# A change to a kernel

A Trainium2 kernel in raw Bass for eight cores. Each change is traced through the code before it is run; then its result is given, and at the end why.

## The inputs

From the reference program:

~~~python
kernel_name = 'mk_prb_d1_jaxref_4096_1995b4'
~~~

The reference program's inputs, by name, type and shape, before any split over the cores:

~~~text
L0_attn_x: float32 [1, 8192, 4096]
L0_attn_Wq: float32 [4096, 4096]
L0_attn_bq: float32 [4096]
L0_attn_Wk: float32 [4096, 4096]
L0_attn_bk: float32 [4096]
L0_attn_Wv: float32 [4096, 4096]
L0_attn_bv: float32 [4096]
L0_attn_bias_weight: float32 [16, 3]
L0_ffn_weight: float32 [4096, 4096]
~~~

## The kernel

This version passes the check below. Parts that the changes do not touch are left out, as marked.

~~~python
import contextlib
import math
import numpy as np
import ml_dtypes
import concourse.bass as bass
import concourse.mybir as mybir
F32 = mybir.dt.float32
BF16 = mybir.dt.bfloat16
A = mybir.AluOpType
AX = mybir.AxisListType.X
ACT = mybir.ActivationFunctionType
BF = ml_dtypes.bfloat16
L = 8192
DM = 4096
FS = 512
HD = 256
NM = 16
KCH = 32
NG = 8
NS = 16
MCN = 64
EPS = 1e-5
MAGIC = 12582912.0
KB = 1024
LA = 2
WSLOT = 12
TM = 3
# ... lines 28 to 57 left out
def build():
# ... lines 59 to 66 left out
    d_wf = nc.dram_tensor("wf", [DM, DM], F32, kind="ExternalInput").ap()
# ... lines 68 to 79 left out
    d_rows = nc.dram_tensor("rows_scr", [3, L], F32, kind="Internal").ap()
# ... lines 81 to 84 left out
    def at(name, shape, dtype, off):
        end = off + int(np.prod(shape[1:])) * mybir.dt.size(dtype)
        assert end <= ARENA_PP, (name, end)
        return nc.alloc_sbuf_tensor_at(name, shape, dtype, offset=base + off)
    RA, RB, RC, RD, RE, RF = (0, 32 * KB, 64 * KB + 256, 96 * KB + 256, 128 * KB + 256, 160 * KB + 256)
    RG = RF + 32 * KB
    wkT = at("wkT", [128, KCH, FS], BF16, RA)
    wqT = at("wqT", [128, KCH, FS], BF16, RB)
    wvT = at("wvT", [128, KCH, FS], BF16, RC)
    K_res = at("Kres", [128, 2, L], BF16, RA)
    V_res = at("Vres", [128, MCN, HD + 2], BF16, RB)
    wiT = at("wiT", [128, KCH, FS], BF16, RC)
    xn = [at(f"xn{i}", [128, KCH, 512], BF16, (RD, RE)[i]) for i in range(2)]
    xi = [at(f"xi{i}", [128, KCH, 512], BF16, (RD, RE)[i]) for i in range(2)]
    wqb = [at(f"wqb{i}", [128, 4, 512], BF16, RE + 4 * KB * i) for i in range(8)]
    wkl = [at(f"wkl{i}", [128, 2048], F32, (RE if i < 4 else RB - 32 * KB) + 8 * KB * i) for i in range(8)]
    ring = [at(f"ring{i}", [128, 2048], F32, RF + 8 * KB * i) for i in range(4)]
    ringb = [at(f"ringb{i}", [128, 2048], BF16, RF + 8 * KB * i) for i in range(4)]
    first = [at(f"first{i}", [128, 2048], F32, RC + 8 * KB * i) for i in range(4)]
    firstb = [at(f"firstb{i}", [128, 2048], BF16, RC + 8 * KB * i) for i in range(4)]
    stg = at("stg", [128, 2048], BF16, RG)
# ... lines 106 to 113 stand in the diff
    xs = [at(f"xs{i}", [128, HD], F32, RE + KB * i) for i in range(4)]
    yt = [at(f"yt{i}", [128, FS], F32, RF + 16 * KB + 2 * KB * i) for i in range(4)]
    _pk = [RG + 8 * KB + 256]
    def sb(n, s, d):
        off = _pk[0]
        t = at(n, s, d, off)
        _pk[0] = off + ((int(np.prod(s[1:])) * mybir.dt.size(d) + 31) // 32) * 32
        return t
    bv_bc = sb("bv_bc", [128, FS], F32)
    wfp = sb("wfp", [128, 64], F32)
    ones_f = sb("ones_f", [128, 128], F32)
    wft = sb("wft", [128, 1], F32)
    s_wcol = sb("s_wcol", [128, 1], F32)
    r_wcol = sb("r_wcol", [128, 1], F32)
    rec = sb("rec", [128, 4], F32)
# ... lines 129 to 134 stand in the diff
    sx_all = sb("sx_all", [128, 64], F32)
    rmul = sb("rmul", [128, 64], F32)
    ones_b = sb("ones_b", [128, 128], BF16)
    c_T = sb("c_T", [128, 256], BF16)
    bkT = sb("bkT", [128, 4], F32)
    bqT = sb("bqT", [128, 4], F32)
    bqTb = sb("bqTb", [128, 4], BF16)
    bqe = sb("bqe", [128, 4], F32)
    c_eps = sb("c_eps", [128, 1], F32)
    nmx = sb("nmx", [128, 4, NM], F32)
    nqk = sb("nqk", [128, 2], F32)
    nsr = sb("nsr", [128, 2], F32)
    eb = sb("eb", [128, 1], F32)
    st_bn = sb("st_bn", [128, 48], F32)
    st_mv = sb("st_mv", [128, 8, 2], F32)
# ... lines 150 to 155 stand in the diff
    c_bwT = at("c_bwT", [3, 2], F32, RA + 30 * KB + 768)
    c_A = at("c_A", [2, 64], F32, RA + 31 * KB)
    c_Abf = at("c_Abf", [2, 64], BF16, RA + 31 * KB + 256)
    es = contextlib.ExitStack()
# ... lines 160 to 166 stand in the diff
    s_bqm, s_bqe = sem("BQM"), sem("BQE")
    s_ld = [sem(f"LD{i}") for i in range(4)]
    s_vself, s_aself, s_pself = sem("VSELF"), sem("ASELF"), sem("PSELF")
# ... lines 170 to 178 left out
    s_mean, s_rs = sem("MEANS"), sem("RSTDS")
    s_rowm, s_rowr, s_rowf = sem("MEANROW"), sem("RSTDROW"), sem("RMULROW")
    s_bcm, s_bcr, s_bc2 = sem("MEANBC"), sem("RSTDBC"), sem("FFNBC")
    s_xc, s_sc, s_rm = sem("CENTRED"), sem("SCALED"), sem("RMUL")
    s_fold = sem("FOLD")
# ... lines 184 to 190 stand in the diff
    s_one = sem("VONES")
    s_q2 = [sem(f"Q2LD{i}") for i in range(2)]
    s_sr, s_ex, s_pv, s_ac, s_ae = sem("SCORE"), sem("EXP"), sem("PV"), sem("ACCDONE"), sem("ACCEV")
# ... lines 194 to 206 left out
    tiles = [("tm", 0, g) for g in range(4)]
    tiles += [("wq", 0, g) for g in range(4)]
    tiles += [("wv", 0, g) for g in range(8)]
    tiles += [("tm", m, g) for m in range(1, TM + 1) for g in range(8)]
    def units_of(m):
        if m < 4:
            return range(16 + 5 * (m - 2), 21 + 5 * (m - 2))
        return range(26 + 4 * (m - 4), min(30 + 4 * (m - 4), 4 * NM))
    plan = {}
    for m in range(2, NM):
# ... lines 217 to 226 stand in the diff
    def ring_free(t):
        if t[0] == "tm":
            u = 4 * t[1] + t[2] // 2
            if t[1] >= TM:
                return (s_rg, ranged(u)) if early_range(t[1], t[2] // 2) else (s_bs, 2 * u + t[2] % 2 + 1)
            return (s_xnt[1], u + 1) if t[2] % 2 else (s_tg, 8 * u + 8)
        if t[0] == "fm":
            return s_xc, 8 * (t[1] - TM) + t[2] + 1
# ... lines 235 to 237 left out
    def landed(t):
        if t[0] == "tm" and t[1] == 0 and t[2] >= 4:
# ... lines 240 to 244 left out
    def tm_tile(m, g):
        if m == 0 and g >= 4:
            return first[g - 4], firstb[g - 4]
        n = pos["tm", m, g]
        return ring[n % 4], ringb[n % 4]
# ... lines 250 to 271 stand in the diff
    def ring2_free(t):
        if t[0] == "xi":
            return s_xit, 8 * t[1] + t[2] + 1
        return s_t2, others.index(t) + 1
    flat3 = [("xi", lt, g) for lt in range(1, NS) for g in range(8)]
    pos3 = {t: n for n, t in enumerate(flat3)}
# ... lines 278 to 283 stand in the diff
        return (s_ac, 4 * (s + 1)) if mc == MCN - 1 else (s_pv, 63 * s + mc + 1)
    def tile_src(t):
        kind, m, g = t
        if kind == "fm":
# ... lines 288 to 290 left out
        if kind == "tm":
            r = (4 * m + g // 2) * 128
            return d_x[r:r + 128, (g % 2) * 2048:(g % 2 + 1) * 2048]
        if kind == "wf":
# ... lines 295 to 303 left out
    def sync_prog(e):
        for g in range(4):
            load(e, ("tm", 0, g))
        for g in range(4, 8):
            e.dma_start(out=first[g - 4][:], in_=tile_src(("tm", 0, g))).then_inc(s_tf[g - 4], 16)
# ... lines 309 to 314 left out
        for t in tiles[pos["tm", 1, 0]:]:
# ... lines 316 to 324 left out
        def q_load(s):
            h, lt = divmod(s, NS)
            e.dma_start(out=q2[s % 2][:], in_=d_qscr[h * HD:(h + 1) * HD, lt * 512:(lt + 1) * 512].rearrange(
                "(a p) t -> p a t", p=128)).then_inc(s_q2[s % 2], 16)
        e.wait_ge(s_xc, 8 * (NM - TM))
        e.wait_ge(s_bs, 8 * NM)
# ... lines 331 to 335 left out
        q_load(0)
# ... lines 337 to 340 left out
        for c in range(7):
            v_chunk(0, c)
        for sl in range(4):
# ... lines 344 to 358 stand in the diff
                            e.wait_ge(s_yst[lc], 16 * s)
                        else:
                            e.wait_ge(s_pg, 12 * NM)
                        e.dma_start(out=xs[lc][:], in_=d_xsl[r:r + 128, 0:HD]).then_inc(s_xs[lc], 16)
        for c in range(8):
            i = 15 * MCN + 8 * c + 7
            e.wait_ge(s_sr, i + 1)
# ... lines 366 to 382 left out
        for s in range(NS, 2 * NS):
            lt = s - NS
            e.wait_ge(s_sr, MCN * s)
            if s + 1 < 2 * NS:
                q_load(s + 1)
            for lc in range(4):
                if lt + 1 < NS:
# ... lines 390 to 392 left out
        for lc in range(4):
            e.wait_ge(s_out[lc], 16 * NS)
    def vector_prog(e):
        nv = [0]
        def then_self(inst):
            nv[0] += 1
# ... lines 399 to 404 stand in the diff
        def bilinear():
            e.wait_ge(s_cst, 16 * 7)
            e.wait_ge(s_amm, 1)
            then_self(e.tensor_mul(out=c_A[:], in0=pb[7][0:2, 0:64], in1=c_rc[:]))
            wait_self()
            then_self(e.tensor_add(out=c_A[:], in0=c_A[:], in1=c_dc[:]))
            then_self(e.tensor_copy(out=bqTb[:], in_=bqT[:]))
            wait_self()
            e.tensor_copy(out=c_Abf[:], in_=c_A[:]).then_inc(s_abf, 1)
        def range_half(src, g, last):
            then_self(e.reduce_max(out=mx2[:, g % 2, g // 2:g // 2 + 1], in_=src, axis=AX))
            e.tensor_reduce(out=mn2[:, g % 2, g // 2:g // 2 + 1], in_=src, axis=AX, op=A.min).then_inc(last, 1)
        def moments(m, lc):
            u = 4 * m + lc
            if u:
                e.wait_ge(s_mv, u)
            for h in range(2):
                e.wait_ge(*landed(("tm", m, 2 * lc + h)))
                src = tm_tile(m, 2 * lc + h)[0]
                for i in range(4):
                    j = h * 4 + i
                    inst = e.bn_stats(out=st_bn[:, j * 6:j * 6 + 6], in_=src[:, i * 512:(i + 1) * 512])
                    if i < 3:
                        then_self(inst)
                    else:
                        inst.then_inc(s_bs, 1)
            wait_self()
            e.wait_ge(s_bs, 2 * u + 2)
            if u >= 8:
                e.wait_ge(s_sd, u - 7)
            e.bn_aggr(out=st_mv[:, u % 8, :], in_=st_bn[:]).then_inc(s_mv, 1)
        def means(m, lc):
            u = 4 * m + lc
            e.wait_ge(s_mv, u + 1)
            e.tensor_copy(out=stat[:, m, 1, lc:lc + 1], in_=st_mv[:, u % 8, 0:1]).then_inc(s_mean, 1)
        def rstds(m, lc):
            u = 4 * m + lc
            e.wait_ge(s_sd, u + 1)
            e.reciprocal(out=stat[:, m, 0, lc:lc + 1], in_=st_sd[:, u % 8:u % 8 + 1]).then_inc(s_rs, 1)
        def spread(m, lc):
            if not early_range(m, lc):
                return
            for h in range(2):
                src = tm_tile(m, 2 * lc + h)[0][:]
                then_self(e.reduce_max(out=mx2[:, h, lc:lc + 1], in_=src, axis=AX))
                inst = e.tensor_reduce(out=mn2[:, h, lc:lc + 1], in_=src, axis=AX, op=A.min)
                if h == 0:
                    then_self(inst)
                else:
                    inst.then_inc(s_rg, 1)
            wait_self()
            e.wait_ge(s_rg, ranged(4 * m + lc))
            then_self(e.tensor_max(out=stat[:, m, 2, lc:lc + 1], in0=mx2[:, 0, lc:lc + 1], in1=mx2[:, 1, lc:lc + 1]))
            then_self(e.tensor_tensor(out=stat[:, m, 3, lc:lc + 1], in0=mn2[:, 0, lc:lc + 1],
                                      in1=mn2[:, 1, lc:lc + 1], op=A.min))
        def normed_tokens(m, lc):
            u = 4 * m + lc
            means(m, lc)
            rstds(m, lc)
            e.wait_ge(s_mean, u + 1)
            e.wait_ge(s_rs, u + 1)
            halves = tm_tile(m, 2 * lc), tm_tile(m, 2 * lc + 1)
            for h in range(2):
                if u:
                    e.wait_ge(s_tg, 8 * u - 4 + 4 * h)
                if h:
                    e.wait_ge(s_xnt[0], u + 1)
# ... lines 472 to 482 stand in the diff
        def centre(m, g):
            t = ring[pos["fm", m, g] % 4]
            p, part = g % 2, g // 2
            e.wait_ge(*landed(("fm", m, g)))
            if g == 0:
                e.wait_ge(s_bcm, 16 * (m - TM + 1))
                e.wait_ge(s_pg, 12 * (m - 1))
            e.tensor_tensor(out=xn[m % 2][:, 8 * part:8 * part + 8, 256 * p:256 * p + 256],
                            in0=chunks(t, 256), in1=bc[:, 1:2, 256 * p:256 * p + 256].broadcast_to([128, 8, 256]),
                            op=A.subtract).then_inc(s_xc, 1)
        def scale(m, r):
            n = 12 * m + r
            if r == 0:
# ... lines 496 to 501 stand in the diff
            spread(u // 4, u % 4)
        for lc in range(4):
            moments(0, lc)
            normed_tokens(0, lc)
# ... lines 506 to 511 left out
        def fold_evict(k):
            e.wait_ge(s_fold, k + 1)
# ... lines 514 to 573 stand in the diff
        e.reduce_max(out=nqk[:, 1:2], in_=nmx[:, 2:4, :].rearrange("p a b -> p (a b)"), axis=AX).then_inc(s_nq, 1)
        e.wait_ge(s_nsq, 1)
        then_self(e.tensor_mul(out=eb[:], in0=nsr[:, 0:1], in1=nsr[:, 1:2]))
# ... lines 577 to 579 left out
        def normalise(s):
            h, lt = divmod(s, NS)
            for lc in range(4):
                e.wait_ge(s_ae, 4 * s + lc + 1)
                then_self(e.reciprocal(out=rec[:, lc:lc + 1], in_=accs[:, lc, HD:HD + 1]))
            for lc in range(4):
# ... lines 586 to 589 left out
                e.scalar_tensor_tensor(out=dst, in0=accs[:, lc, 0:HD], scalar=rec[:, lc:lc + 1], in1=dst,
                                       op0=A.mult, op1=A.add).then_inc(s_nrm, 1)
        def stats2_end(s):
            wait_self()
# ... lines 594 to 600 stand in the diff
            then_self(e.tensor_sub(out=tmpa[:], in0=hi, in1=mean))
            then_self(e.tensor_sub(out=tmpb[:], in0=mean, in1=lo))
            wait_self()
            then_self(e.tensor_max(out=tmpa[:], in0=tmpa[:], in1=tmpb[:]))
            wait_self()
            then_self(e.tensor_mul(out=tmpa[:], in0=tmpa[:], in1=rstd))
            wait_self()
            then_self(e.tensor_scalar(out=sx_all[:, cols], in0=tmpa[:], scalar1=1.0 / 127.0, scalar2=1e-8,
                                      op0=A.mult, op1=A.max))
            wait_self()
# ... lines 611 to 616 stand in the diff
        def weight_scale():
            e.wait_ge(s_wfm, 1)
            then_self(e.tensor_scalar_mul(out=s_wcol[:], in0=pb[7][:, 0:1], scalar1=1.0 / (DM * DM)))
            wait_self()
            then_self(e.tensor_scalar_add(out=r_wcol[:], in0=s_wcol[:], scalar1=1e-8))
            wait_self()
            then_self(e.reciprocal(out=r_wcol[:], in_=r_wcol[:]))
            wait_self()
        def wi_group(t, g):
            then_self(e.tensor_scalar(out=t, in0=t, scalar1=r_wcol[:], scalar2=1.0,
                                      op0=A.mult, op1=A.min))
            wait_self()
            then_self(e.tensor_scalar(out=t, in0=t, scalar1=-1.0, scalar2=MAGIC, op0=A.max, op1=A.add))
            wait_self()
            e.tensor_scalar(out=wiT[:, 4 * g:4 * g + 4, :], in0=t, scalar1=MAGIC, scalar2=None,
                            op0=A.subtract).then_inc(s_t2, 1)
        def xi_tile(t, lt, g):
# ... lines 634 to 641 left out
            if lt == 1 and g == 0:
                for c in range(4):
                    e.wait_ge(s_yst[c], 16 * NS)
            if lt >= 2:
                e.wait_ge(s_ff, 4 * (lt - 2) + 2 * p + 2)
            e.tensor_scalar(out=xi[lt % 2][:, 8 * part:8 * part + 8, cols], in0=x_, scalar1=MAGIC, scalar2=MAGIC,
                            op0=A.add, op1=A.subtract).then_inc(s_xit, 1)
        for s in range(NS):
            if s == WSLOT:
                weight_scale()
            for k, t in enumerate(tiles2[s]):
                n = pos2[t]
                src = ring[n % 3][:]
                e.wait_ge(s_l2[n % 3], 16 * (n // 3 + 1))
                if t[0] == "tm":
                    range_half(src, t[2], s_t2)
                elif t[0] == "wf":
                    e.tensor_reduce(out=wfp[:, t[2]:t[2] + 1], in_=src, axis=AX, op=A.add,
                                    apply_absolute_value=True).then_inc(s_t2, 1)
                elif t[0] == "wi":
# ... lines 662 to 672 stand in the diff
        then_self(e.tensor_scalar_mul(out=sx_all[:], in0=sx_all[:], scalar1=s_wcol[:]))
        wait_self()
# ... lines 675 to 678 left out
        def ffn_out(lt, lc):
# ... lines 680 to 682 left out
            e.scalar_tensor_tensor(out=yt[lc][:], in0=pb[7][:], scalar=sx_all[:, n:n + 1], in1=yt[lc][:],
                                   op0=A.mult, op1=A.add).then_inc(s_y, 1)
        for lt in range(NS):
            normalise(NS + lt - 1)
            for lc in range(4):
                if lt + 1 < NS:
# ... lines 689 to 692 left out
    def scalar_prog(e):
        def std(m, lc):
            u = 4 * m + lc
            e.wait_ge(s_mv, u + 1)
            if u >= 8:
                e.wait_ge(s_rs, u - 7)
            e.activation(out=st_sd[:, u % 8:u % 8 + 1], in_=st_mv[:, u % 8, 1:2], func=ACT.Sqrt, bias=c_eps[:]).then_inc(s_sd, 1)
        def evict(m, r):
            n = 12 * m + r
            sl = n % 4
            if m >= TM and r < 8:
                e.wait_ge(s_sc, 8 * (m - TM) + r + 1)
            else:
                e.wait_ge(s_pg, n + 1)
            if m >= TM and r == 8:
                e.wait_ge(s_rs, 4 * m + 4)
            if n >= 4:
                e.wait_ge(s_ob[sl], 16 * (n // 4))
            src = pb[n % 6][:]
            if r < 8:
# ... lines 713 to 721 stand in the diff
                e.activation(out=ob[sl][:], in_=src, func=ACT.Copy,
                             scale=stat[:, m, 0, r - 8:r - 7]).then_inc(s_ev, 1)
            e.wait_ge(s_ev, n + 1)
            if r < 8:
                scr = d_kscr if r < 4 else d_qscr
                dst = scr[(r % 4) * 128:(r % 4 + 1) * 128, m * 512:(m + 1) * 512]
            else:
                dst = d_vscr[m * 512 + (r - 8) * 128:m * 512 + (r - 7) * 128, :]
            e.dma_start(out=dst, in_=ob[sl][:]).then_inc(s_ob[sl], 16)
        def wk_cast(g):
# ... lines 732 to 734 left out
            e.copy(out=wkT[:, 4 * g:4 * g + 4, :], in_=chunks(wkl[g], 512)).then_inc(s_wkc, 1)
        def tr_evict(m, lc):
            for q in range(8):
                t = 8 * (4 * m + lc) + q
                e.wait_ge(s_tg, t + 1)
                e.copy(out=xn[m % 2][:, 4 * q:4 * q + 4, lc * 128:(lc + 1) * 128],
                       in_=pb[tr_bank(m, t)][:].rearrange("p (a b) -> p a b", b=128)).then_inc(s_te, 1)
        for lc in range(4):
            std(0, lc)
            tr_evict(0, lc)
        for g in range(8):
            wk_cast(g)
        for r in range(4):
# ... lines 748 to 768 stand in the diff
        std(2, 1)
        for r in range(4):
            evict(1, r)
        for lc in range(4):
            tr_evict(2, lc)
            evict(1, 4 + 2 * lc)
# ... lines 775 to 790 stand in the diff
                e.wait_ge(s_ac, 4 * s + lc + 1)
                if s:
# ... lines 793 to 795 left out
                e.copy(out=accs[:, lc, :], in_=pb[lc][:, 0:HD + 1]).then_inc(s_ae, 1)
        for i in range(2 * NS * MCN):
            s, mc = divmod(i, MCN)
            e.wait_ge(s_sr, i + 1)
            if i >= 4:
                e.wait_ge(*pv_done(i - 4))
            e.activation(out=expS[i % 4][:], in_=pb[s_bank[i % 3]][:], func=ACT.Exp, bias=eb[:]).then_inc(s_ex, 1)
            if mc == 1 and s:
                acc_evict(s - 1)
        acc_evict(2 * NS - 1)
    def tensor_prog(e):
        e.wait_ge(s_cst, 16 * 7)
        e.matmul(pb[7][0:2, 0:64], c_bwT[:], c_bivf[:], start=True, stop=True).then_inc(s_amm, 1)
        def bias_mm():
            e.wait_ge(s_tdma, 16 * 32)
            e.wait_ge(s_abf, 1)
            for j in range(4):
                inst = e.matmul(pb[7][:, j:j + 1], c_T[:, (j // 2) * 128:(j // 2 + 1) * 128], bqTb[:, j:j + 1],
                                start=True, stop=True)
            inst.then_inc(s_bqm, 1)
        def bank_free(n):
            if n >= 6:
                e.wait_ge(s_ev, n - 5)
                k = n - 6
                m, r = divmod(k, 12)
                if r < 8:
                    e.wait_ge(s_sq, 8 * m + r + 1)
        def proj_group(m, r, w, k):
# ... lines 824 to 831 left out
            return e.matmul(pb[n % 6][:], lhs, rhs, start=(k == 0), stop=(k == KCH - 1))
        def streamed(m, r0, w, ready):
            for r in range(r0, r0 + 4):
                bank_free(12 * m + r)
            for g in range(8):
                ready(g)
                for k in range(4 * g, 4 * g + 4):
                    for r in range(r0, r0 + 4):
                        inst = proj_group(m, r, w, k)
                        if k == KCH - 1:
                            inst.then_inc(s_pg, 1)
        def transpose_group(m, t):
# ... lines 844 to 846 left out
                e.wait_ge(s_xnt[h], u + 1)
            prior = t - len(t_bank[m])
# ... lines 849 to 856 stand in the diff
                f = 4 * (q % 4) + j
                inst = e.matmul(pb[tr_bank(m, t)][:, j * 128:(j + 1) * 128], src[:, f * 128:(f + 1) * 128], c_id[:],
                                start=(j == 0), stop=(j == 3))
            inst.then_inc(s_tg, 1)
        def transpose_unit(m, lc):
            for q in range(8):
                transpose_group(m, 8 * (4 * m + lc) + q)
        def by_group(m, r, w):
            bank_free(12 * m + r)
            for k in range(KCH):
                if m == 1 and r % 2 == 0 and k % 4 == 0:
                    transpose_group(2, 8 * (8 + r // 2 - 2) + k // 4)
                if m >= TM and r == 0 and k % 8 == 0:
                    e.wait_ge(s_xc, 8 * (m - TM) + 2 * (k // 8) + 2)
                inst = proj_group(m, r, w, k)
# ... lines 872 to 885 stand in the diff
                k = 4 * g + kk
                if k >= 4:
                    e.wait_ge(s_fev[k % 2], (k - 4) // 2 + 1)
                if k == 1:
                    e.wait_ge(s_bqe, 1)
                if k == 2:
                    e.wait_ge(s_ev, 3)
                    e.wait_ge(s_sq, 3)
                if k == 3:
                    e.wait_ge(s_ev, 4)
                    e.wait_ge(s_sq, 4)
                for oc in range(4):
                    inst = e.matmul(pb[f_bank[k % 4]][:, oc * 128:(oc + 1) * 128],
# ... lines 899 to 901 left out
                inst.then_inc(s_fold, 1)
        def tokens_ready(m):
            e.wait_ge(s_te, 32 * (m + 1))
        def k_halves(m):
# ... lines 906 to 912 stand in the diff
                for r in range(4):
                    for k in range(KCH):
                        inst = e.matmul(pb[(12 * m + r) % 6][:, cols], wkT[:, k, r * 128:(r + 1) * 128],
                                        xn[m % 2][:, k, cols], start=(hf == 0 and k == 0),
                                        stop=(hf == 1 and k == KCH - 1))
                    if hf == 1:
                        inst.then_inc(s_pg, 1)
        def k_ready0(g):
            e.wait_ge(s_wkc, g + 1)
        def q_ready0(g):
            if g + 2 < 8:
                fold(g + 2)
            for i in range(2):
# ... lines 926 to 933 stand in the diff
                    transpose_unit(0, lc)
                tokens_ready(0)
# ... lines 936 to 939 left out
                streamed(0, 4, wqT, q_ready0)
                norm_mm(0, 0)
                norm_mm(0, 1)
                streamed(0, 8, wvT, v_ready0)
            else:
                if m == 1:
                    k_halves(1)
                elif m == 2:
# ... lines 948 to 956 stand in the diff
                e.wait_ge(s_q2[s % 2], 16 * (s // 2 + 1))
            if s in (0, NS) and mc % 8 == 0:
                e.wait_ge(s_kc[mc // 8], 16 * (s // NS + 1))
            if i == 0:
                e.wait_ge(s_nr, 4 * NM)
            if i == 1:
                e.wait_ge(s_ev, 12 * NM)
            if i >= 3:
                e.wait_ge(s_ex, i - 2)
            for d in range(2):
                inst = e.matmul(pb[s_bank[i % 3]][:], K_res[:, d, mc * 128:(mc + 1) * 128], q2[s % 2][:, d, :],
                                start=(d == 0), stop=(d == 1))
            inst.then_inc(s_sr, 1)
        def pv(i):
            s, mc = divmod(i, MCN)
# ... lines 972 to 974 left out
            if s in (0, NS) and mc % 8 == 0:
                e.wait_ge(s_vc[mc // 8], 16 * (s // NS + 1))
            for lc in range(4):
                if mc == 0 and s:
                    e.wait_ge(s_ae, 4 * (s - 1) + lc + 1)
                inst = e.matmul(pb[lc][:, 0:HD + 1], expS[i % 4][:, lc * 128:(lc + 1) * 128], V_res[:, mc, 0:HD + 1],
                                start=(mc == 0), stop=(mc == MCN - 1))
                if mc == MCN - 1:
                    inst.then_inc(s_ac, 1)
            if mc < MCN - 1:
                inst.then_inc(s_pv, 1)
        def ffn(lt, lc):
# ... lines 987 to 992 left out
            for k in range(KCH):
                inst = e.matmul(pb[7][:], xi[lt % 2][:, k, lc * 128:(lc + 1) * 128], wiT[:, k, :],
                                start=(k == 0), stop=(k == KCH - 1))
            inst.then_inc(s_ff, 1)
# ... lines 997 to 999 left out
        for i in range(NI):
            s, mc = divmod(i, MCN)
            if i == WSLOT * MCN:
                e.wait_ge(s_wfs, 1)
                e.matmul(pb[7][:, 0:1], ones_f[:], wft[:], start=True, stop=True).then_inc(s_wfm, 1)
            if s >= NS and mc % 16 == 0:
                ffn(s - NS, mc // 16)
# ... lines 1007 to 1009 left out
    def gpsimd_prog(e):
        for dst, src in ((c_bwT, d_bwT), (c_bivf, d_bivf), (c_rc, d_rc), (c_dc, d_dc), (bkT, d_bk), (bqT, d_bq),
                         (c_id, d_id)):
            e.dma_start(out=dst[:], in_=src).then_inc(s_cst, 16)
        e.wait_ge(*landed(("tm", 0, 5)))
# ... lines 1015 to 1018 left out
        for g in range(4, 8):
            e.wait_ge(*((s_xnt[1], g // 2 + 1) if g % 2 else (s_tg, 8 * (g // 2) + 8)))
# ... lines 1021 to 1050 stand in the diff
        e.dma_start(out=bv_bc[:], in_=d_bv[0:1, :].partition_broadcast(128)).then_inc(s_bvl, 16)
        e.wait_ge(s_bvl, 16)
        def y0_store(s):
            for lc in range(4):
# ... lines 1055 to 1063 stand in the diff
                        ).then_inc(s_bc2, 16)
        for s in range(NS):
            if s:
                y0_store(s - 1)
# ... lines 1068 to 1077 stand in the diff
            r = lt * 512 + lc * 128
            e.wait_ge(s_nrm, 64 + n + 1)
            e.dma_start(out=d_out[r:r + 128, :], in_=yt[lc][:]).then_inc(s_out[lc], 16)
        def y_bias(lt, lc):
            e.wait_ge(s_yl[lc], 32 * (lt + 1))
# ... lines 1083 to 1088 stand in the diff
            for lc in range(4):
                if lt:
                    out_store(lt - 1, lc)
            for lc in range(4):
                y_bias(lt, lc)
        for lc in range(4):
            out_store(NS - 1, lc)
# ... lines 1096 to 1102 left out
def make_in_maps(inputs, ncore=8):
# ... lines 1104 to 1112 left out
    wf = np.ascontiguousarray(np.asarray(inputs["L0_ffn_weight"], np.float32))
# ... lines 1114 to 1118 left out
    for c in range(ncore):
        sl = slice(FS * c, FS * (c + 1))
        m = dict(
# ... lines 1122 to 1128 left out
            wf=wf,
# ... lines 1130 to 1150 left out
~~~

## The check

Each version is built for the chip and then run in the instruction-level simulator with its race detector on. The run must end, and the outputs must be finite and agree with the reference within bounds. A version can fail by a data race, a semaphore race, a deadlock, NaN or inf, wrong values, a read of memory that it has not written, or a refusal by the build. The simulator fills memory that was never written with NaN and refuses most reads of bytes that still belong to an earlier tile.

## Change 1, to the kernel above

~~~diff
--- before.py
+++ after.py
@@ -106,8 +106,7 @@
     bc = at("bc", [128, 2, 512], F32, RG)
     c_id = at("c_id", [128, 128], BF16, RB + 32 * KB)
     ob = [at(f"ob{i}", [128, 512], BF16, RG + 4 * KB + KB * i) for i in range(4)]
-    sq = [at(f"sq{i}", [128, 512], BF16, RG + 8 * KB + KB * i) for i in range(2)]
-    sqs = [at(f"sqs{i}", [128, 512], BF16, RG + 10 * KB + KB * i) for i in range(2)]
+    sq = [at(f"sq{i}", [128, 512], BF16, RG + 8 * KB + KB * i) for i in range(4)]
     expS = [at(f"expS{i}", [128, 512], BF16, RF + 24 * KB + KB * i) for i in range(4)]
     q2 = [at(f"q2{i}", [128, 2, 512], BF16, RF + 28 * KB + 2 * KB * i) for i in range(2)]
     accs = at("accs", [128, 4, HD + 1], F32, RG + 4 * KB)
@@ -129,6 +128,7 @@
     tmpa = sb("tmpa", [128, 4], F32)
     tmpb = sb("tmpb", [128, 4], F32)
     tmpr = sb("tmpr", [128, 4], F32)
+    frow = [sb(f"frow{i}", [128, 32], F32) for i in range(4)]
     assert _pk[0] <= RG + 12 * KB
     _pk[0] = RG + 12 * KB
     stat = sb("stat", [128, NM, 4, 4], F32)
@@ -150,6 +150,7 @@
     st_sd = sb("st_sd", [128, 8], F32)
     mx2 = sb("mx2", [128, 2, 4], F32)
     mn2 = sb("mn2", [128, 2, 4], F32)
+    prow = sb("prow", [128, 32], F32)
     c_bivf = at("c_bivf", [3, 64], F32, RA + 30 * KB)
     c_rc = at("c_rc", [2, 64], F32, RA + 30 * KB + 256)
     c_dc = at("c_dc", [2, 64], F32, RA + 30 * KB + 512)
@@ -160,7 +161,7 @@
     pb = [es.enter_context(nc.psum_tensor(f"pb{i}", [128, 512], F32)) for i in range(8)]
     s_bank = (6, 4, 5)
     f_bank = (6, 7, 2, 3)
-    t_bank = ((4, 5, 6), (4, 5, 6, 7), (6,))
+    t_bank = ((4, 5, 6), (0, 1), (6,))
     def sem(name):
         return es.enter_context(nc.semaphore(name))
     s_cst, s_abf, s_amm, s_tdma, s_ini = sem("CST"), sem("ABF"), sem("AMM"), sem("TDMA"), sem("INI")
@@ -184,7 +185,8 @@
     s_fev = [sem(f"FOLDEV{i}") for i in range(2)]
     s_pg, s_ev = sem("PROJGROUP"), sem("PROJEV")
     s_ob = [sem(f"OBSTORE{i}") for i in range(4)]
-    s_sq, s_sqs, s_nm, s_nr = sem("SQUARE"), sem("SQSUM"), sem("NORMMM"), sem("NORMRED")
+    s_sq, s_nm, s_nr = sem("SQUARE"), sem("NORMMM"), sem("NORMRED")
+    s_pr, s_fr = sem("PROJROWS"), sem("FFNROWS")
     s_nq, s_nsq, s_eb = sem("NORMMAX"), sem("NORMSQRT"), sem("EXPBIAS")
     s_kc = [sem(f"KCHUNK{i}") for i in range(8)]
     s_vc = [sem(f"VCHUNK{i}") for i in range(8)]
@@ -217,10 +219,9 @@
         tm = [("tm", u // 4, 2 * (u % 4) + h) for u in units_of(m) for h in range(2)] if m < NM - 2 else []
         fm = [("fm", m + 1, g) for g in range(8)] if m + 1 < NM else []
         if m == 2:
-            order = tm[:8] + [t for p in zip(fm, tm[8:]) for t in p] + fm[len(tm) - 8:]
+            order = tm[:4] + [t for p in zip(fm, tm[4:6]) for t in p] + fm[2:] + tm[6:]
         else:
-            n = min(len(tm), 8)
-            order = [t for p in zip(fm, tm) for t in p] + tm[n:] + fm[n:]
+            order = [t for p in zip(fm, tm[:4]) for t in p] + fm[len(tm[:4]):] + tm[4:]
         plan[m] = order
         tiles += order
     pos = {t: n for n, t in enumerate(tiles)}
@@ -250,22 +251,25 @@
     def wq_tile(g):
         return first[g - 4] if g >= 4 else ring[pos["wq", 0, g] % 4]
     def early_range(m, lc):
-        return m >= 7 and lc < 2
+        return m >= 6 and lc >= 2
     def ranged(u):
         return sum(early_range(v // 4, v % 4) for v in range(u + 1))
+    late = [u for u in range(4 * NM) if not early_range(u // 4, u % 4)]
     tiles2, nwf = [], 0
     for s in range(NS):
-        per = [("tm", s, g) for g in range(8) if not early_range(s, g // 2)]
-        for k in range(3 if s < 7 else 9):
-            if nwf < 64:
-                per.insert(2 * k + 1, ("wf", 0, nwf))
-                nwf += 1
+        n = 3 if s < WSLOT else 2
+        per = [("tm", u // 4, 2 * (u % 4) + h) for u in late[:n] for h in range(2)]
+        late = late[n:]
+        for k in range(min(6, 64 - nwf)):
+            per.insert(2 * k + 1, ("wf", 0, nwf))
+            nwf += 1
         if s == WSLOT:
             per += [("wi", 0, g) for g in range(8)]
         if s > WSLOT:
             per += [("xi", 0, g) for g in range(8) if g // 4 == s - WSLOT - 1]
         tiles2.append(per)
-    assert nwf == 64
+    assert nwf == 64 and not late
+    last_late = {m: max(g for per in tiles2 for k, m_, g in per if k == "tm" and m_ == m) for m in range(NM)}
     flat2 = [t for per in tiles2 for t in per]
     pos2 = {t: n for n, t in enumerate(flat2)}
     others = [t for t in flat2 if t[0] != "xi"]
@@ -278,6 +282,8 @@
     def norm_bank(m, j):
         return 7 if m == 1 else 6 + j % 2
     def tr_bank(m, t):
+        if m == 1 and t >= 48:
+            return 4 + t % 2
         return t_bank[m][t % len(t_bank[m])]
     def pv_done(i):
         s, mc = divmod(i, MCN)
@@ -344,15 +350,16 @@
             e.wait_ge(s_ob[sl], 16 * (3 * 16))
         v_chunk(0, 7)
         for s in range(NS):
-            if s >= 1:
-                e.wait_ge(s_sr, MCN * s)
-            q_load(s + 1)
             for k, t in enumerate(tiles2[s]):
+                if k == 2:
+                    if s >= 1:
+                        e.wait_ge(s_sr, MCN * s)
+                    q_load(s + 1)
                 n = pos2[t]
                 if n >= 3:
                     e.wait_ge(*ring2_free(flat2[n - 3]))
                 e.dma_start(out=ring[n % 3][:], in_=tile_src(t)).then_inc(s_l2[n % 3], 16)
-                if k == 1:
+                if k == 5 or k == len(tiles2[s]) - 1 < 5:
                     for lc in range(4):
                         r = s * 512 + lc * 128
                         if s >= 1:
@@ -399,6 +406,7 @@
             inst.then_inc(s_vself, 1)
         def wait_self():
             e.wait_ge(s_vself, nv[0])
+        e.memset(stat[:].rearrange("p a b c -> p (a b c)"), 0.0)
         e.memset(c_eps[:], EPS)
         e.memset(ones_b[:], 1.0)
         e.memset(c_T[:], 0.0).then_inc(s_ini, 1)
@@ -472,11 +480,6 @@
                 e.tensor_scalar(out=halves[0][1][:] if h else stg[:], in0=halves[h][0][:],
                                 scalar1=stat[:, m, 1, lc:lc + 1], scalar2=stat[:, m, 0, lc:lc + 1],
                                 op0=A.subtract, op1=A.mult).then_inc(s_xnt[h], 1)
-        def norm_sum(m, j):
-            e.wait_ge(s_sq, 8 * m + 2 * j + 2)
-            if 4 * m + j >= 2:
-                e.wait_ge(s_nm, 4 * m + j - 1)
-            e.tensor_tensor(out=sqs[j % 2][:], in0=sq[0][:], in1=sq[1][:], op=A.add).then_inc(s_sqs, 1)
         def norm_max(m, j):
             e.wait_ge(s_nm, 4 * m + j + 1)
             e.reduce_max(out=nmx[:, j, m:m + 1], in_=pb[norm_bank(m, j)][:], axis=AX).then_inc(s_nr, 1)
@@ -496,6 +499,13 @@
                 e.wait_ge(s_bcr, 16 * (m - TM + 1))
             e.wait_ge(s_pg, n + 1)
             e.tensor_tensor(out=pb[n % 6][:], in0=pb[n % 6][:], in1=bc[:, 0, :], op=A.mult).then_inc(s_sc, 1)
+        def proj_rows(m):
+            e.wait_ge(s_mean, min(4 * (m + 2) + 4, 4 * NM))
+            if m > 1:
+                e.wait_ge(s_rs, 4 * (m + 1) + 4)
+                e.wait_ge(s_rowr if m > 2 else s_rowm, 64 * (m - 2) if m > 2 else 64)
+            lo = min(m + 1, NM - 2)
+            e.transpose(out=prow[:], in_=stat[:, lo:lo + 2, :, :].rearrange("p a b c -> p (a b c)")).then_inc(s_pr, 1)
         def unit_stats(u):
             moments(u // 4, u % 4)
             means(u // 4, u % 4)
@@ -514,60 +524,49 @@
             e.tensor_copy(out=wqT[:, k, :], in_=pb[f_bank[k % 4]][:]).then_inc(s_fev[1], 1)
         for g in range(2):
             wq_cast(g)
-        norm_sum(0, 0)
-        norm_sum(0, 1)
         wq_cast(2)
         for g in range(8):
             if g + 3 < 8:
                 wq_cast(g + 3)
             for k in range(4 * g + 1, 4 * g + 4, 2):
                 fold_evict(k)
-        for j in range(2, 4):
-            norm_sum(0, j)
-            norm_max(0, j - 2)
-        for j in range(2, 4):
+        for j in range(2):
             norm_max(0, j)
         for lc in range(4):
             moments(1, lc)
             normed_tokens(1, lc)
-        moments(2, 0)
-        normed_tokens(2, 0)
-        moments(2, 1)
-        norm_sum(1, 0)
-        norm_sum(1, 1)
-        normed_tokens(2, 1)
-        moments(2, 2)
-        normed_tokens(2, 2)
-        norm_max(1, 0)
-        norm_sum(1, 2)
-        moments(2, 3)
-        normed_tokens(2, 3)
-        norm_max(1, 1)
-        norm_sum(1, 3)
+            if lc == 1:
+                norm_max(0, 2)
+                norm_max(0, 3)
+        for lc in range(4):
+            moments(2, lc)
+            if lc > 1:
+                norm_max(1, lc - 2)
+            normed_tokens(2, lc)
+        norm_max(1, 2)
         for lc in range(4):
             unit_stats(4 * TM + lc)
-        norm_max(1, 2)
+        proj_rows(1)
         norm_max(1, 3)
         for m in range(2, NM):
-            for u in range(4 * TM, 4 * TM + 4) if m == 2 else units_of(m - 1) if m < NM - 1 else ():
-                rstds(u // 4, u % 4)
             todo = plan[m]
-            for r in range(8):
-                for t in todo[r * len(todo) // 8:(r + 1) * len(todo) // 8]:
+            for r in range(12):
+                for t in todo[r * len(todo) // 12:(r + 1) * len(todo) // 12]:
                     if t[0] == "fm":
                         centre(t[1], t[2])
                     elif t[2] % 2:
                         unit_stats(4 * t[1] + t[2] // 2)
-                if m >= TM:
+                if m >= TM and r < 8:
                     scale(m, r)
-                if m >= TM and r in (1, 2):
-                    norm_max(m - 1, r + 1)
-                if r in (3, 5, 7):
-                    norm_sum(m, r // 2 - 1)
-            norm_max(m, 0)
-            norm_sum(m, 3)
-            norm_max(m, 1)
-        norm_max(NM - 1, 2)
+                if r == 1 and m > 2:
+                    norm_max(m - 1, 3)
+                if r == 6:
+                    for u in range(4 * TM, 4 * TM + 4) if m == 2 else units_of(m - 1) if m < NM - 1 else ():
+                        rstds(u // 4, u % 4)
+                    if m + 1 < NM:
+                        proj_rows(m)
+                if r in (6, 8, 10):
+                    norm_max(m, r // 2 - 3)
         norm_max(NM - 1, 3)
         e.wait_ge(s_nr, 4 * NM)
         then_self(e.reduce_max(out=nqk[:, 0:1], in_=nmx[:, 0:2, :].rearrange("p a b -> p (a b)"), axis=AX))
@@ -594,7 +593,7 @@
             mean, rstd = stat[:, s, 1, :], stat[:, s, 0, :]
             hi, lo = stat[:, s, 2, :], stat[:, s, 3, :]
             cols = slice(4 * s, 4 * s + 4)
-            late = slice(2, 4) if early_range(s, 0) else slice(0, 4)
+            late = slice(0, 2) if early_range(s, 3) else slice(0, 4)
             then_self(e.tensor_max(out=hi[:, late], in0=mx2[:, 0, late], in1=mx2[:, 1, late]))
             then_self(e.tensor_tensor(out=lo[:, late], in0=mn2[:, 0, late], in1=mn2[:, 1, late], op=A.min))
             wait_self()
@@ -611,6 +610,14 @@
             then_self(e.reciprocal(out=tmpr[:], in_=sx_all[:, cols]))
             wait_self()
             e.tensor_mul(out=rmul[:, cols], in0=tmpr[:], in1=rstd).then_inc(s_rm, 1)
+        def ffn_row_tiles(half):
+            e.wait_ge(s_rm, 8 * half + 8)
+            mean = nmx[:].rearrange("p a b -> p (a b)")[:, 32 * half:32 * half + 32]
+            then_self(e.tensor_copy(out=mean.rearrange("p (a b) -> p a b", b=4),
+                                    in_=stat[:, 8 * half:8 * half + 8, 1, :]))
+            wait_self()
+            e.transpose(out=frow[2 * half][:], in_=mean).then_inc(s_fr, 1)
+            e.transpose(out=frow[2 * half + 1][:], in_=rmul[:, 32 * half:32 * half + 32]).then_inc(s_fr, 1)
         def weight_mean():
             e.wait_ge(*ring2_free(("wf", 0, 63)))
             e.reduce_sum(out=wft[:], in_=wfp[:], axis=AX).then_inc(s_wfs, 1)
@@ -662,11 +669,13 @@
                     wi_group(chunks(ring[n % 3], 512), t[2])
                 else:
                     xi_tile(ring[n % 3], 0, t[2])
-                if k == 0 and s:
+                if k == 2 and s:
                     normalise(s - 1)
-                if t == ("tm", s, 7):
+                if t[0] == "tm" and t[2] == last_late[t[1]]:
                     e.wait_ge(*ring2_free(t))
-                    stats2_end(s)
+                    stats2_end(t[1])
+                    if t[1] in (7, 15):
+                        ffn_row_tiles(t[1] // 8)
                 if t == ("wf", 0, 63):
                     weight_mean()
         wait_self()
@@ -713,9 +722,9 @@
                 b = (bkT if r < 4 else bqe)[:, r % 4:r % 4 + 1]
                 e.activation(out=ob[sl][:], in_=src, func=ACT.Identity, bias=b).then_inc(s_ev, 1)
                 k = 8 * m + r
-                if k >= 2:
-                    e.wait_ge(s_sqs, k // 2)
-                e.activation(out=sq[r % 2][:], in_=src, func=ACT.Square, bias=b).then_inc(s_sq, 1)
+                if k >= 4:
+                    e.wait_ge(s_nm, k // 2 - 1)
+                e.activation(out=sq[r % 4][:], in_=src, func=ACT.Square, bias=b).then_inc(s_sq, 1)
             elif m < TM:
                 e.copy(out=ob[sl][:], in_=src).then_inc(s_ev, 1)
             else:
@@ -748,21 +757,26 @@
             evict(0, r)
         e.wait_ge(s_bqm, 1)
         e.copy(out=bqe[:], in_=pb[7][:, 0:4]).then_inc(s_bqe, 1)
-        for k in range(0, 32, 2):
-            e.wait_ge(s_fold, k + 1)
-            e.copy(out=wqT[:, k, :], in_=pb[f_bank[k % 4]][:]).then_inc(s_fev[0], 1)
-        e.wait_ge(s_bqe, 1)
-        for g in range(8):
+        def wv_cast(g):
             e.wait_ge(*landed(("wv", 0, g)))
             if g == 0:
                 e.wait_ge(s_wqc, 8)
             e.copy(out=wvT[:, 4 * g:4 * g + 4, :], in_=chunks(ring[pos["wv", 0, g] % 4], 512)).then_inc(s_wvc, 1)
-            if g == 3:
-                for r in range(4, 8):
-                    evict(0, r)
+        for k in range(0, 32, 2):
+            e.wait_ge(s_fold, k + 1)
+            e.copy(out=wqT[:, k, :], in_=pb[f_bank[k % 4]][:]).then_inc(s_fev[0], 1)
+            if k >= 18 and k % 4 == 2:
+                wv_cast((k - 18) // 4)
+        e.wait_ge(s_bqe, 1)
+        for r in range(4, 8):
+            evict(0, r)
+            wv_cast(r)
+        for lc in range(2):
+            std(1, lc)
+            tr_evict(1, lc)
         for r in range(8, 12):
             evict(0, r)
-        for lc in range(4):
+        for lc in range(2, 4):
             std(1, lc)
             tr_evict(1, lc)
         std(2, 0)
@@ -775,16 +789,16 @@
             if lc in (0, 1):
                 std(2, 2 + lc)
             evict(1, 5 + 2 * lc)
-        for u in range(4 * TM, 4 * TM + 4):
-            std(u // 4, u % 4)
         for m in range(2, NM):
+            prior = range(4 * TM, 4 * TM + 4) if m == 2 else list(units_of(m - 1))[2:] if m < NM - 1 else ()
+            now = list(units_of(m))[:2] if m < NM - 2 else ()
             for r in range(12):
                 if r == 11 and m == NM - 1:
                     e.wait_ge(s_nq, 1)
                     e.activation(out=nsr[:], in_=nqk[:], func=ACT.Sqrt).then_inc(s_nsq, 1)
                 evict(m, r)
-            for u in units_of(m) if m < NM - 2 else ():
-                std(u // 4, u % 4)
+                for u in prior if r == 3 else now[:1] if r == 5 else now[1:] if r == 8 else ():
+                    std(u // 4, u % 4)
         e.wait_ge(s_eb, 1)
         def acc_evict(s):
             for lc in range(4):
@@ -849,8 +863,11 @@
             if prior >= 0:
                 e.wait_ge(s_te, prior + 1)
             if t == 32:
-                e.wait_ge(s_ev, 12)
-            if t in (34, 35, 64):
+                e.wait_ge(s_ev, 8)
+                e.wait_ge(s_sq, 8)
+            if t in (48, 49):
+                e.wait_ge(s_ev, 11 + t - 48)
+            if t == 64:
                 e.wait_ge(s_nr, 4)
             src = tm_tile(m, 2 * (u % 4))[1] if h else stg
             for j in range(4):
@@ -872,14 +889,17 @@
             inst.then_inc(s_pg, 1)
         def norm_mm(m, j):
             q = 4 * m + j
-            e.wait_ge(s_sqs, q + 1)
+            e.wait_ge(s_sq, 2 * q + 2)
             if q >= 2:
                 e.wait_ge(s_nr, q - 1)
             if m == 1:
                 e.wait_ge(s_nr, q)
             if q == 8:
                 e.wait_ge(s_te, 96)
-            e.matmul(pb[norm_bank(m, j)][:], ones_b[:], sqs[j % 2][:], start=True, stop=True).then_inc(s_nm, 1)
+            for i in range(2):
+                inst = e.matmul(pb[norm_bank(m, j)][:], ones_b[:], sq[(2 * j + i) % 4][:], start=(i == 0),
+                                stop=(i == 1))
+            inst.then_inc(s_nm, 1)
         def fold(g):
             e.wait_ge(s_wqc, g + 1)
             for kk in range(4):
@@ -906,7 +926,7 @@
             for r in range(4):
                 bank_free(12 * m + r)
             for hf in range(2):
-                for lc in range(2 * hf, 2 * hf + 2):
+                for lc in range(2 * hf, 4 * hf):
                     transpose_unit(m, lc)
                 e.wait_ge(s_te, 32 * m + 16 * hf + 16)
                 cols = slice(hf * 256, (hf + 1) * 256)
@@ -926,8 +946,10 @@
                 e.wait_ge(s_fev[i], 2 * (g + 1))
         def v_ready0(g):
             e.wait_ge(s_wvc, g + 1)
-            if g >= 6:
-                norm_mm(0, g - 4)
+            if g in (4, 6):
+                norm_mm(0, g // 2)
+            if g in (5, 7):
+                transpose_unit(1, g // 2 - 2)
         for m in range(NM):
             if m == 0:
                 for lc in range(4):
@@ -948,9 +970,8 @@
                     tokens_ready(2)
                 for r in range(4 if m == 1 else 0, 12):
                     by_group(m, r, (wkT, wqT, wvT)[r // 4])
-                    if r in (6, 8, 10):
-                        norm_mm(m, r // 2 - 3)
-                norm_mm(m, 3)
+                    if r in (4, 6, 8, 10):
+                        norm_mm(m, r // 2 - 2)
         def qk(i):
             s, mc = divmod(i, MCN)
             if mc == 0:
@@ -1021,30 +1042,29 @@
             e.dma_start(out=first[g - 4][:], in_=tile_src(("wq", 0, g))).then_inc(s_wql[g], 16)
         for g in range(8):
             load(e, ("wv", 0, g))
-        rows = d_rows.rearrange("k (m c p) -> k m p c", c=4, p=128)
-        def row_store(k, m, ready, done):
-            e.wait_ge(ready, 4 * m + 4)
-            e.dma_start(out=rows[k, m], in_=stat[:, m, k, :], allow_slow_non_contiguous=True).then_inc(done, 16)
+        def row_store(k, m, col, done):
+            for b in range(4):
+                e.dma_start(out=d_rows[k, m * 512:(m + 1) * 512].rearrange("(c b i) -> b c i", b=4, i=32)[b],
+                            in_=prow[32 * b + col:32 * b + col + 4, :]).then_inc(done, 16)
         def row_load(k, m, done, landed_at, there):
             e.wait_ge(done, landed_at)
             e.dma_start(out=bc[:, k, :], in_=d_rows[k, m * 512:(m + 1) * 512].rearrange(
                 "(a b) -> a b", a=1).partition_broadcast(128)).then_inc(there, 16)
-        for m in range(TM + 1):
-            row_store(1, m, s_mean, s_rowm)
+        e.wait_ge(s_pr, 1)
+        row_store(1, TM, 20, s_rowm)
         e.wait_ge(s_tg, 32 * TM)
-        row_load(1, TM, s_rowm, 16 * (TM + 1), s_bcm)
-        for m in range(2, NM):
-            if m + 1 < NM:
-                row_store(0, m + 1, s_rs, s_rowr)
-            if m + 2 < NM:
-                row_store(1, m + 2, s_mean, s_rowm)
-            if m + 1 < NM:
-                if m >= TM:
-                    e.wait_ge(s_sc, 8 * (m - TM) + 8)
-                row_load(0, m + 1, s_rowr, 16 * (m + 2 - TM), s_bcr)
-            if m + 2 < NM:
+        row_load(1, TM, s_rowm, 64, s_bcm)
+        for m in range(2, NM - 1):
+            e.wait_ge(s_pr, m)
+            row_store(0, m + 1, 0 if m < NM - 2 else 16, s_rowr)
+            if m < NM - 2:
+                row_store(1, m + 2, 20, s_rowm)
+            if m >= TM:
+                e.wait_ge(s_sc, 8 * (m - TM) + 8)
+            row_load(0, m + 1, s_rowr, 64 * (m - 1), s_bcr)
+            if m < NM - 2:
                 e.wait_ge(s_xc, 8 * (m + 1 - TM) + 8)
-                row_load(1, m + 2, s_rowm, 16 * (m + 3), s_bcm)
+                row_load(1, m + 2, s_rowm, 64 * m, s_bcm)
         e.wait_ge(s_pg, 12 * 15 + 8)
         e.memset(V_res[:, :, HD:HD + 2], 1.0).then_inc(s_one, 1)
         e.wait_ge(s_nr, 4 * NM)
@@ -1055,9 +1075,15 @@
                 r = s * 512 + lc * 128
                 e.wait_ge(s_nrm, 4 * s + lc + 1)
                 e.dma_start(out=d_y0[r:r + 128, :], in_=xs[lc][:]).then_inc(s_yst[lc], 16)
+        def ffn_row_store(half):
+            e.wait_ge(s_fr, 2 * half + 2)
+            for k in range(2):
+                for b in range(4):
+                    e.dma_start(out=d_rows[1 + k, 4096 * half:4096 * half + 4096].rearrange(
+                        "(x b i) -> b x i", b=4, i=32)[b],
+                                in_=frow[2 * half + k][32 * b:32 * b + 32, :]).then_inc(s_rowf, 16)
         def ffn_rows(lt):
-            e.wait_ge(s_rowm, 16 * NM)
-            e.wait_ge(s_rowf, 16 * (NS if lt else 1))
+            e.wait_ge(s_rowf, 128 * (lt // 8 + 1))
             if lt:
                 e.wait_ge(s_xit, 8 * lt)
             e.dma_start(out=bc[:], in_=d_rows[1:3, lt * 512:(lt + 1) * 512].partition_broadcast(128)
@@ -1068,10 +1094,8 @@
             for lc in range(4):
                 e.wait_ge(s_xs[lc], 16 * (s + 1))
                 e.tensor_tensor(out=xs[lc][:], in0=xs[lc][:], in1=bv_bc[:, 0:HD], op=A.add).then_inc(s_xb, 1)
-            e.wait_ge(s_rm, s + 1)
-            e.dma_start(out=rows[2, s], in_=rmul[:, 4 * s:4 * s + 4],
-                        allow_slow_non_contiguous=True).then_inc(s_rowf, 16)
             if s == WSLOT:
+                ffn_row_store(0)
                 ffn_rows(0)
         def out_store(lt, lc):
             n = 4 * lt + lc
@@ -1083,6 +1107,7 @@
             e.tensor_tensor(out=yt[lc][:, HD:FS], in0=yt[lc][:, HD:FS], in1=bv_bc[:, HD:FS],
                             op=A.add).then_inc(s_yb, 1)
         y0_store(NS - 1)
+        ffn_row_store(1)
         for lt in range(NS):
             if lt + 1 < NS:
                 ffn_rows(lt + 1)
~~~

### Trace

1. The diff in order.
   - `sqs` goes; `sq` grows to four 1 KiB slots in the same 4 KiB.
   - `frow` (four [128,32] F32) and `prow` are added.
   - `t_bank[1]` becomes (0, 1). `s_sqs` goes; `s_pr` and `s_fr` come.
   - `plan[m]` is reordered. `early_range` is now m >= 6, lc >= 2; `late` reshapes `tiles2`.
   - `tr_bank` gives 4 + t % 2 for m = 1, t >= 48.
   - Sync: `q_load` moves to k == 2, the xs loads to k == 5.
   - Vector: `stat` memset; `norm_sum` removed; `proj_rows` and `ffn_row_tiles` added; the main loop runs 12 slots per m, with `rstds` and `proj_rows` at r == 6.
   - Scalar: `sq` waits on `s_nm`; `wv_cast` interleaved; units (1,0) and (1,1) evicted early; `std` moved inside the r loop.
   - Tensor: new waits for t = 32, 48, 49; `norm_mm` is two matmuls; `k_halves` transposes only units 2 and 3; `v_ready0` transposes units 0 and 1.
   - Pool: `row_store` reads `prow`; `ffn_row_store` reads `frow`.

2. Space. The lower area starts at RG + 8448. The sizes are `bv_bc` 2048, `wfp` 256, `ones_f` 512, three [128,1] tiles 96, `rec` 32, three tmp tiles 96 and `frow` 512, 3552 in all. The end is RG + 12000, below the asserted RG + 12288. `prow` adds 128 bytes in the upper area, whose total cannot be formed from the printed lines.

3. `sq` reuse. Slot r % 4 for k = 4 was read by `norm_mm` 0, and the wait is `s_nm >= k // 2 - 1` = 1. For k = 8 the wait is 3, past norm 2, which read slots 0 and 1 for k = 4, 5. At the last, k = 127, it is 62, past norm 61, which read k = 122, 123. `norm_mm(q)` waits `s_sq >= 2q + 2`. The slots close.

4. Do the early transposes meet an open projection bank? `streamed(0, 8)` uses n = 8..11, banks 2, 3, 4, 5. Transposes t = 32..47 use banks 0 and 1, last held by n = 6, 7; t = 32 waits `s_ev >= 8` and `s_sq >= 8`. For t = 48, 49, banks 4 and 5 wait `s_ev >= 11` and 12, so n = 10, 11 are evicted. `k_halves` hf = 0 waits `s_te >= 48` before writing banks 0..3. `range(2*hf, 4*hf)` is empty and then 2, 3, while `v_ready0` gives g // 2 - 2 = 0 at g = 5 and 1 at g = 7. All four units are covered once.

5. Can that order hang? At g = 5 the tensor queue needs `s_sq` 8, from `evict(0, 7)`. That follows `wv_cast(6)` and needs `s_nm >= 2`, from norms issued before the stream. `normed_tokens(1, 0)` needs `std(1, 0)`, which scalar issues after `wv_cast(7)`; that tile reuses the slot of `wv` 3, already cast. `norm_mm(0, 2)` needs `s_nr >= 1`, issued by vector before `moments(1, 0)`. No cycle here.

6. `prow` contents. With 32 x 32 blocks, as the Trainium skill's VectorE page describes the DVE transpose, prow[32b + col, i] = stat[32b + i, col]. Column = 16 * (m offset) + 4k + lc. For m = 2, lo = 3: rstd of 3 at 0, mean of 4 at 16 + 4 = 20. For m = 14, lo = 14: rstd of 15 at 16. These match `row_store`. Never-written `stat` columns hold the memset's 0.0.

7. Is `prow` overwritten under a running store? `proj_rows(3)` waits only `s_rowr >= 64`, while the `s_rowm` stores also read it. Vector has already run `centre(4, 0)`, the first entry of `plan[3]`, which waits `s_bcm >= 32`. That load followed Pool's `s_rowm >= 128`, so both stores have landed.

8. Are the waits of `proj_rows` met at r == 6? Its first line is `e.wait_ge(s_mean, min(4 * (m + 2) + 4, 4 * NM))`. The only printed increment of `s_mean` is in `means`, on the vector queue itself. So every needed `means` must come earlier in this same program.
   - `proj_rows(1)`: needs 16. `normed_tokens` gives units 0..11 and the four `unit_stats` give 12..15. Met.
   - `proj_rows(2)`: needs 20, so units through 19.

9. Counting m = 2. `units_of(2)` is range(16, 21), so `tm` has 10 entries and `fm` 8. The order is `tm[:4]`, then fm0, tm4, fm1, tm5, then `fm[2:]` (6), then `tm[6:]` (4): 18 entries. Unit 16 ends at index 1, 17 at 3, 18 at 7; unit 19 occupies 14 and 15, unit 20 takes 16 and 17. Slot r takes `todo[r * 18 // 12:(r + 1) * 18 // 12]`; r = 6 ends at 126 // 12 = 10, so indices 0..9 have run. `s_mean` is then 16 + 3 = 19.

10. Could anything else raise it to 20? The r == 6 block follows the todo slice: `rstds` for units 12..15, then `proj_rows(2)`. Unit 19 has its odd half at index 15, taken at r = 10 (15..16). That lies behind the wait in one in-order queue. Pool, scalar, sync and tensor have no printed increment of `s_mean`; the old code treated it as a plain unit count (`s_mean` 4 * m + 4), which fits one increment per unit. The vector queue therefore stops at 19 < 20 for ever.

11. Is r == 6 of m = 2 reached? `rstds(15)` needs `s_sd >= 16`; scalar issues std(12..15) after `evict(2, 3)`, which needs no scaling since m < TM. `centre(3, 0)` waits for `s_bcm >= 16`, given by Pool after `s_pr` 1 and `s_tg >= 96`. Both are available.

12. The same count at m = 3: `units_of(3)` is 21..25, order fm/tm pairs for four tm, then four fm, then six tm. Indices 0..9 hold units 21 and 22, so `s_mean` would be 23 against 24. At m = 4 the order has 16 entries, 16 * 7 // 12 = 9, units 26 and 27 done: 28 against 28, met. The shortfall is therefore at m = 2 and m = 3 only.

13. Remaining places, briefly. `ffn_row_tiles` runs on s = 7 and 15, with `rmul` complete through `s_rm`. `nmx` is reused after the norm maxima were consumed by earlier vector work. `frow` overlays the former `sq` area after projections end.

14. Weighing. The bank moves, the `sq` ring and the `prow` reuse close by their waits. The vector engine waiting for its own later `means` is independent of schedule: after it stops, `norm_max(2, 0)` and all later centring never run, so tensor and scalar stall too. The forecast is a hang in the projection phase at m = 2.

Verdict before the run: it deadlocks (chance of passing: 4 in 100).

### Result

The version deadlocked.

~~~text
DeadlockException: Deadlock detected!
simulate(): machine quiescent with 5 timeline(s) still parked — deadlock:
  Core 0: DVE waits for an instruction of its own.
  Core 0: DVE is stuck at I-2247 (EventSemaphore, just before kernel.py:508): MEANS (Sem153) is 19 and must be >= 20. DVE I-2279 (TensorCopy, kernel.py:447) would add 1, but comes 32 instructions after this wait, on the same engine; 44 more instructions would add to it.
  Core 0: SP is stuck at I-272 (EventSemaphore, just before kernel.py:309): CENTRED (Sem161) is 4 and must be >= 5. DVE I-2254 (TensorTensor, kernel.py:493) would add 1, but comes 7 instructions after I-2247, where DVE is stuck; 99 more instructions would add to it.
  Core 0: PE is stuck at I-16557 (EventSemaphore, just before kernel.py:900): NORMRED (Sem175) is 8 and must be >= 9. DVE I-2252 (TensorReduce, kernel.py:485) would add 1, but comes 5 instructions after I-2247, where DVE is stuck; 55 more instructions would add to it.
  Core 0: ACT is stuck at I-6881 (EventSemaphore, just before kernel.py:729): PROJGROUP (Sem167) is 33 and must be >= 34. PE I-16593 (Matmult, kernel.py:846) would add 1, but comes 36 instructions after I-16557, where PE is stuck; 158 more instructions would add to it.
  Core 0: PL is stuck at I-40986 (EventSemaphore, just before kernel.py:1047): PROJROWS (Sem176) is 1 and must be >= 2. DVE I-2250 (StreamTranspose, kernel.py:508) would add 1, but comes 3 instructions after I-2247, where DVE is stuck; 12 more instructions would add to it.
~~~

## Trying a fix

Steps 8 to 11 found it: MEANS 19 against 20 at I-2247, with unit 19 behind `proj_rows(2)`. Step 12 gives 23 against 24 at m = 3, but misses m = 13: 12 entries, unit 63 ends at index 7, so 63 against 64. Slot 10 covers all three.

~~~diff
--- before.py
+++ after.py
@@ -503,5 +503,5 @@
             e.wait_ge(s_mean, min(4 * (m + 2) + 4, 4 * NM))
             if m > 1:
-                e.wait_ge(s_rs, 4 * (m + 1) + 4)
+                e.wait_ge(s_rs, 16 if m == 2 else units_of(m - 1)[-1] + 1)
                 e.wait_ge(s_rowr if m > 2 else s_rowm, 64 * (m - 2) if m > 2 else 64)
             lo = min(m + 1, NM - 2)
@@ -561,5 +561,5 @@
                 if r == 1 and m > 2:
                     norm_max(m - 1, 3)
-                if r == 6:
+                if r == 10:
                     for u in range(4 * TM, 4 * TM + 4) if m == 2 else units_of(m - 1) if m < NM - 1 else ():
                         rstds(u // 4, u % 4)
~~~

By slot 10, units 19, 23 and 63 are done, and the new rows are first needed at m + 1. Moving `rstds` along keeps `spread` of unit 63 ordered before the transpose. The second edit counts every reciprocal just issued: at m = 3 unit 20 also writes `stat[:, 5]`, which the transpose reads, yet the old wait stopped at 20. Later phases, never reached, and left-out lines remain the main risk. Chance of passing: 72 in 100.

The patched version passed the check.

The pass confirms that slot 10 lets the kernel end, and the vector queue still supplies its own counts. It cures the hang. It gives up slack: `rstds` and `proj_rows` leave slot 6 for every m, though only three needed it, so Pool gets the rows later. The wider `s_rs` wait was not run alone and is not proven needed. The patched version was not run on a chip.

## Why change 1 failed

A wait in an in-order queue must come after every increment it counts, when that queue is their only source. The rule rests on the code and the message; the Trainium skill's PSUM page calls the VectorE queue strict FIFO. Before the change Pool waited on `s_mean` in `row_store`, so the vector engine could go on to finish the units. A chip would hang too.

The trace in hindsight. The forecast of a hang at m = 2 was right; steps 8 to 10 decided it.

Step 12 is false in "The shortfall is therefore at m = 2 and m = 3 only". The cause of the try adds m = 13. Neither m = 3 nor m = 13 was reached in the failing run, so both rest on the count.

Step 5 is false in "that tile reuses the slot of `wv` 3". Tiles ("tm", 1, 0) and ("tm", 1, 1) stand at positions 16 and 17 and reuse the slots of `wv` 4 and 5, which are cast before `std(1, 0)` all the same.

Step 2 is false in "whose total cannot be formed from the printed lines". The printed `sb` calls of the upper area, from `stat` to `prow`, come to 3296 bytes; what is not printed is the limit, `ARENA_PP`.

Step 13 is false in "runs on s = 7 and 15". The code tests `t[1]`, not `s`: the last late unit of block 7 is entry 27 of `late`, three to a slot, so the first call falls in slot s = 9.

Step 11's doubt is settled: DVE reached the wait.

To carry over. When a wait is moved into a loop whose own queue supplies the count, add up the increments issued before it for every loop index, including the last short ones, not just the first.
